# A change to a kernel

A Trainium2 kernel in raw Bass. Each change is traced through the code before it is run; then its result is given, and at the end why.

## The inputs

The reference program's inputs, by name, type and shape:

~~~text
L0_attn_X: float32 [8, 512, 128]
L0_attn_W_KQV: float32 [384, 128]
L0_attn_W_O: float32 [128, 128]
L0_ffn_norm_scale: float32 [128]
L0_ffn_gate_w: float32 [128, 8]
L0_ffn_gate_b: float32 [8]
L0_ffn_mlp1_w: float32 [8, 128, 512]
L0_ffn_mlp1_b: float32 [8, 512]
L0_ffn_mlp2_w: float32 [8, 256, 128]
L0_ffn_mlp2_b: float32 [8, 128]
~~~

## The kernel

This version passes the check below. Parts that the changes do not touch are left out, as marked.

~~~python
from contextlib import ExitStack
import numpy as np
import concourse.bass as bass
from concourse import mybir
F32 = mybir.dt.float32
BF16 = mybir.dt.bfloat16
I32 = mybir.dt.int32
U32 = mybir.dt.uint32
ALU = mybir.AluOpType
ACT = mybir.ActivationFunctionType
AX = mybir.AxisListType
P = 128
B, S, D = 8, 512, 128
H, DH = 16, 8
E, I = 8, 256
NQ = S // P
NT = B * NQ
HG = 4
NG = H // HG
HALF = H // 2
VC = 16
LIMIT, ALPHA, EPS, THETA = 7.0, 1.702, 1e-5, 10000.0
MASKED = -1e30
K_PART = (0, 0, 0, 1, 1, 2)
Q_PART = (0, 1, 2, 0, 1, 0)
MROW = 96
PT_AT = (0, 640, 1024, 512)
PT_COLS = 1280
UNITS = 5
GLU_AT = 5
STEPS = UNITS * H // 2
W1_AT, W2_AT, B2_AT, B1_AT = 0, 2 * I, 2 * I + 2 * D, 2 * I + 2 * D + D // 2
W_COLS = B1_AT + 8
GLU_B, LIN_LO, LIN_HI, LIN_B = (B1_AT + 2 * n for n in range(4))
NF = (B * S * 2) // P + E
LAG = 3
XBUF, FBUF, HBUF, WBUF = 3, 3, LAG, LAG + 1
MASKED_BY_PE = (0, 6, 7)
SELECTS = 3
def every_512(head):
    return bass.AP(tensor=head.tensor, offset=head.offset, ap=[head.ap[0], [512, 3], [1, P]])
def timeline():
    at = {i: [[] for _ in range(STEPS)] for i in range(-2, B + 2)}
    def put(i, k, name, which):
        at[i + k // STEPS][k % STEPS].append((name, which))
    for b in range(B):
        i = b - 2
        q0 = 11 if i >= 0 else 1
        if b >= 2:
            put(i, q0 - 3, "xq", b)
        for c in range(4):
            put(i, q0 + c, "Q", (b, c))
        for name, k in (("sum", 4), ("hi", 5), ("rest", 7), ("mid", 8), ("low", 10), ("parts", 11)):
            put(i, q0 + k, name, b)
        put(i, 25 if i >= 0 else q0 + 12, "stack", (b, 0))
        put(i, 39 if i >= 0 else q0 + 13, "stack", (b, 1))
        for f in range(2):
            k = 20 * (f + 1)
            put(b - 1, k, "msplit", (b, f))
            put(b - 1, k + 2, "mT", (b, f))
            put(b - 1, k + 2, "mout", (b, f))
            put(b - 1, k + 4, "min", (b, f))
        put(b, 5, "xv", b)
        put(b, 7, "V", b)
        for j in range(H // 2):
            if b not in MASKED_BY_PE:
                put(b, 5 * j + 5, "sel", (b, j))
        for g in range(NG):
            for kt in range(NQ):
                put(b, 10 * g + 12 + kt, "pv", (b, g, kt))
            put(b, 10 * g + 16, "oc", (b, g))
            put(b, 10 * g + 18, "OT", (b, g))
        put(b, 50, "AT", b)
        put(b, 52, "WO", b)
    put(-2, 5, "logits", 0)
    put(-2, 6, "rank", 0)
    put(-2, 6, "route", 0)
    put(-2, 8, "wload", 0)
    put(-2, 13, "rowt", 0)
    put(-2, 14, "e2", 0)
    put(-2, 15, "weigh", 0)
    put(-2, 20, "bias", 0)
    put(-1, 30, "bload", 0)
    for n in range(2 * NT):
        put(-1 if n < SCATTER_FIRST else 0, n if n < SCATTER_FIRST else (n - SCATTER_FIRST), "scatter", n)
    for n in range(NF + LAG):
        i, k = 1 + n // SLOTS, (n % SLOTS) * STEPS // SLOTS
        if n < NF:
            put(i, k - 3, "xload", n)
            put(i, k - 1, "wcopy", n)
            put(i, k + 2, "H", n)
            put(i, k + 3, "tanh", n)
            put(i, k + 3, "lift", n)
            put(i, k + GLU_AT, "glu", n)
        put(i, k, "F", n)
        if n >= LAG:
            put(i, k + 1, "yout", n)
    for c in range(B):
        i, k = (6, 10 * c) if c < 4 else (7, 9 * (c - 4))
        for r in range(2 * NQ):
            put(i, k + r, "gather", (c, r))
        put(i, k + 8, "cload", c)
        for m, d in enumerate((9, 10, 11, 12, 14)):
            put(i, k + d, "mix", (c, m))
        put(i, k + 13, "mtanh", c)
        late = (8 - i) * STEPS + 13 if c == B - 1 else k + 8
        put(i, late, "sload", c)
        late = late + 1 if c == B - 1 else k + 15
        put(i, late, "mix", (c, 5))
        put(i, late + 1, "mix", (c, 6))
        put(i, late + 2, "out", c)
    return at
SLOTS = 15
SCATTER_FIRST = 28
TIMELINE = timeline()
RING = ("Q", "V", "F", "H", "OT", "mT", "AT", "WO")
MIX = 7
def ordinals():
    nth, count, ring = {}, {}, []
    for i, steps in TIMELINE.items():
        for step in steps:
            for name, which in step:
                count[name] = count.get(name, 0) + 1
                nth[name, which] = count[name]
                if name in RING:
                    ring.append((name, which))
    return nth, ring
NTH, RING_USERS = ordinals()
RING_AT = {user: n for n, user in enumerate(RING_USERS)}
def steps():
    for i, ks in TIMELINE.items():
        for k, events in enumerate(ks):
            yield i, k, events
def atleast(eng, sem, n):
    if n > 0:
        eng.wait_ge(sem, n)
def build(nc, x_h, wq_h, wv_h, wo_h, cos_h, sin_h, scale_h, gate_w_h, gate_b_h, w1_h, b1_h, w2_h, b2_h, out_h):
    ctx = ExitStack()
    with ctx:
        def sb(name, shape, dt=F32):
            return ctx.enter_context(nc.sbuf_tensor(name, shape, dt))
        def sem(name):
            return ctx.enter_context(nc.semaphore(name))
        xall = sb("xall", [P, NT, D])
        weights = sb("weights", [P, E, W_COLS])
        chosen = xall[:, :, :].rearrange("p t d -> p (t d)")[:, 0:WBUF * W_COLS].rearrange("p (n c) -> p n c", n=WBUF)
        w1, b1 = weights[:, :, W1_AT:W1_AT + 2 * I], weights[:, :, B1_AT:B1_AT + 4]
        b2 = weights[:, :, B2_AT:B1_AT].bitcast(BF16)
# ... lines 149 to 159 left out
        xp = sb("xp", [P, S])
        xs = sb("xs", [P, XBUF, D])
        slot = sb("slot", [P, FBUF, 2 * P])
        glu, lin, tanh_g = (sb(n, [P, HBUF, I]) for n in ("glu", "lin", "tanh_g"))
        hid = lin
        rowmax = sb("rowmax", [P, NQ, H])
# ... lines 166 to 182 left out
        bank = ctx.enter_context(nc.psum_tensor("bank", [P, 8, 512], F32))
        ST_BANK, S_BANK, PV_BANK, RING_BANK = (0, 1), (2, 3), 4, (5, 6, 7)
        LOGIT_BANK, RANK_BANK = S_BANK
        X_AT, Y_AT = slice(0, P), slice(P, 2 * P)
        NE = NT * E
        lg, oh1, oh2, sc1, sc2, posb = (t[:, n, :] for t in (glu, lin, tanh_g) for n in range(2))
        tot, inc, cmpj = (actsT[:, 0:NE], actsT[:, NE:2 * NE], acts[:, 0:NE])
        cbf = acts[:, NE:NE + NE // 2].bitcast(BF16)
        small = slot[:, :, :].rearrange("p a b -> p (a b)")
        desc, jot, onef, v1, v2, nte, cn, e2, p1, idf = (small[:, NT * n:NT * (n + 1)] for n in range(10))
        desc = desc[:, 0:E]
# ... lines 194 to 198 left out
        def cbuf(n):
            return xall[:, NQ * n:NQ * (n + 1), :]
        y_in = [[cbuf(0), cbuf(1)], [cbuf(2), cbuf(3)]]
        x_c, xn_c, s_c, t_c = cbuf(4), cbuf(5), cbuf(6), cbuf(7)
        def dram(name, shape, dt=F32):
            return nc.dram_tensor(name, shape, dt).ap()
        xnT_d = dram("xnT_d", (P, B * S))
        xn_d = dram("xn_d", (B * S, D))
        s_d = dram("s_d", (B * S, D))
        sorted_d = dram("sorted_d", (NF * P, D))
        y_d = dram("y_d", (NF * P, D))
        parts_d = dram("parts_d", (2, 2, 3, DH, H * S), BF16)
        m_d = dram("m_d", (2, 3, HALF * S), BF16)
        b2_d = dram("b2_d", (3, E * D), BF16)
        small_in, big_in = sem("small_in"), sem("big_in")
        ident_made, consts_made, stacks_made = sem("ident_made"), sem("consts_made"), sem("stacks_made")
        zeroed, zero_rows, xn_out, xnT_out, bias_out, bias_in = (sem(n) for n in (
            "zeroed", "zero_rows", "xn_out", "xnT_out", "bias_out", "bias_in"))
        scattered, routed, rows_scaled, weights_made, weights_chosen = (sem(n) for n in (
            "scattered", "routed", "rows_scaled", "weights_made", "weights_chosen"))
        x_in = [sem(f"x_in{n}") for n in range(B)]
        r_dve, sq_done, xnT_copied, e2_done = sem("r_dve"), sem("sq_done"), sem("xnT_copied"), sem("e2_done")
        xnT_ready, logits_ready, ranks_ready = sem("xnT_ready"), sem("logits_ready"), sem("ranks_ready")
        rows_ready = sem("rows_ready")
        st_ready, exp_done, s_ready, max_done = (sem(n) for n in ("st_ready", "exp_done", "s_ready", "max_done"))
        selected, pv_done, o_copied, acts_done = (sem(n) for n in ("selected", "pv_done", "o_copied", "acts_done"))
        recip_done, pv_zeroed = sem("recip_done"), sem("pv_zeroed")
        split_done, m_written = sem("split_done"), [sem(f"m_written{n}") for n in range(2)]
        m_in = [sem(f"m_in{n}") for n in range(2)]
        stack_in = [[sem(f"stack{par}_in{half}") for half in range(2)] for par in range(2)]
        xq_in, xv_in = sem("xq_in"), sem("xv_in")
        roped, qk_sum, hi_done, rest_done, mid_done, low_done, parts_out = (sem(n) for n in (
            "roped", "qk_sum", "hi_done", "rest_done", "mid_done", "low_done", "parts_out"))
        ready = {n: sem(f"{n}_ready") for n in RING}
        mT_copied, v_copied, aT_copied, s_copied, s_out = (sem(n) for n in (
            "mT_copied", "v_copied", "aT_copied", "s_copied", "s_out"))
        xs_in = [sem(f"xs_in{n}") for n in range(XBUF)]
        y_out = [sem(f"y_out{n}") for n in range(FBUF)]
        slot_copied, halves_read, tanh_done, prod_done, hid_done, lin_biased = (sem(n) for n in (
            "slot_copied", "halves_read", "tanh_done", "prod_done", "hid_done", "lin_biased"))
        c_in, s_in, mix_step, mix_tanh, out_done = (sem(n) for n in ("c_in", "s_in", "mix_step", "mix_tanh", "out_done"))
        gathered = [sem("gathered0"), sem("gathered1")]
        reader = {"Q": (roped, 1), "V": (v_copied, 1), "F": (slot_copied, 1), "H": (halves_read, 2),
                  "OT": (acts_done, 1), "mT": (mT_copied, 1), "AT": (aT_copied, 1), "WO": (s_copied, 1)}
        def ring_bank(user):
            return bank[:, RING_BANK[RING_AT[user] % 3], :]
        def st_units(b, k):
            return b * STEPS + k + 1
        block = ctx.enter_context(nc.Block())
        @block.sync
        def _(sp):
            x_rows = x_h.rearrange("(b t p) d -> b p t d", p=P, t=NQ)
            xn_rows = xn_d.rearrange("(b t p) d -> b p t d", p=P, t=NQ)
            s_rows = s_d.rearrange("(b t p) d -> b p t d", p=P, t=NQ)
            out_rows = out_h.rearrange("(b t p) d -> b p t d", p=P, t=NQ)
            for b in range(B):
                sp.dma_start(xall[:, NQ * b:NQ * (b + 1), :], x_rows[b]).then_inc(x_in[b], 16)
            for dst, src in ((wq[:, :], wq_h), (scale[:, :], scale_h), (gate[:, :], gate_w_h), (cos[:, :], cos_h),
                             (sin[:, :], sin_h),
                             (gate_b[:, :], gate_b_h.partition_broadcast(P).rearrange("p a e -> p (a e)")),
                             (wv[:, :], wv_h), (wo[:, :], wo_h), (b1, b1_h.rearrange("p (e n) -> p e n", e=E)), (b2_raw[:, :], b2_h)):
                sp.dma_start(dst, src).then_inc(small_in, 16)
            for b in range(B):
                sp.wait_ge(rows_ready, NQ * (b + 1))
                sp.dma_start(xn_rows[b], xall[:, NQ * b:NQ * (b + 1), :]).then_inc(xn_out, 16)
            for b in range(B):
# ... lines 265 to 270 left out
            for i, k, events in steps():
                for name, a in events:
                    if name == "xv":
                        if a == 0:
                            sp.wait_ge(xnT_out, 16 * B)
                        sp.wait_ge(ready["Q"], NTH["Q", (min(a + 1, B - 1), 3)])
                        sp.dma_start(xp[:, :], xnT_d[:, a * S:(a + 1) * S]).then_inc(xv_in, 16)
                    elif name == "xq":
                        sp.wait_ge(ready["V"], NTH["V", a - 2])
                        sp.dma_start(xp[:, :], xnT_d[:, a * S:(a + 1) * S]).then_inc(xq_in, 16)
                    elif name == "mout":
# ... lines 282 to 297 left out
                    elif name == "stack":
# ... lines 299 to 302 left out
                        else:
                            sp.wait_ge(st_ready, st_units(b - 2, STEPS // 2 * (half + 1) - 1))
                        src, h0 = parts_d[b % 2], half * HALF
                        loads = [(qs, 0, 0, 0, 3), (qs, 24, 0, 0, 2), (qs, 40, 0, 0, 1)]
                        loads += [(ks, DH * r, 1, part, 1) for r, part in enumerate(K_PART)]
                        assert len(loads) == STACK_LOADS
                        for t, row, qk_at, lo, n in loads:
                            sp.dma_start(t[b % 2][row:row + DH * n, h0:h0 + HALF, :],
                                         src[qk_at, lo:lo + n, :, h0 * S:(h0 + HALF) * S].rearrange("c d x -> (c d) x")
                                         ).then_inc(stack_in[b % 2][half], 16)
                    elif name == "wload":
                        sp.dma_start(w1, w1_h.rearrange("p (e n) -> p e n", e=E)).then_inc(big_in, 16)
                        sp.dma_start(weights[:, :, W2_AT:W2_AT + 2 * D], w2_h.rearrange("p (e n) -> p e n", e=E)).then_inc(big_in, 16)
                    elif name == "bload":
# ... lines 317 to 320 left out
                        sp.dma_start(b2[0:3, :, :], b2_d.rearrange("c (e n) -> c e n", e=E)).then_inc(bias_in, 16)
                    elif name == "xload":
                        if a == 0:
                            sp.wait_ge(scattered, 16 * 2 * NT)
                        atleast(sp, ready["F"], a - XBUF + 1)
                        sp.dma_start(xs[:, a % XBUF, :], sorted_d[a * P:(a + 1) * P, :]).then_inc(xs_in[a % XBUF], 16)
                    elif name == "yout":
                        sp.wait_ge(slot_copied, a + 1)
                        sp.dma_start(y_d[(a - LAG) * P:(a - LAG + 1) * P, :], slot[:, a % FBUF, Y_AT]).then_inc(y_out[a % FBUF], 16)
                    elif name == "WO":
                        sp.wait_ge(s_copied, a + 1)
# ... lines 332 to 344 left out
            sp.wait_ge(xn_out, 16 * B)
            for s in range(FBUF):
                sp.wait_ge(y_out[s], 16 * NF // FBUF)
        @block.gpsimd
        def _(pool):
            n_made = [0]
            def made(ins):
                n_made[0] += 1
                ins.then_inc(consts_made, 1)
                return n_made[0]
# ... lines 355 to 371 left out
            made(nc.gpsimd.tensor_copy(identb[:, :], ident[:, :]))
            made(nc.gpsimd.iota(desc, pattern=[[-1, E]], base=E, channel_multiplier=0, allow_small_or_imprecise_dtypes=True))
            made(nc.gpsimd.iota(jot, pattern=[[P, NT]], base=0, channel_multiplier=0, allow_small_or_imprecise_dtypes=True))
            made(nc.gpsimd.iota(tio, pattern=[[1, NF]], base=0, channel_multiplier=0, allow_small_or_imprecise_dtypes=True))
            made(nc.gpsimd.memset(onef, 1.0))
            assert n_made[0] == CONSTS
# ... lines 378 to 387 left out
            for i, k, events in steps():
                for name, a in events:
# ... lines 390 to 404 left out
                    elif name == "low":
                        pool.wait_ge(mid_done, NTH["mid", a])
                        nc.gpsimd.tensor_tensor(parts[:, :, 2, :], qk[:, :, :], parts[:, :, 1, :], ALU.subtract).then_inc(low_done, 1)
                    elif name == "lift":
                        pool.wait_ge(halves_read, 2 * (a + 1))
                        for c in range(2):
                            at = slice(P * c, P * (c + 1))
                            nc.gpsimd.tensor_scalar(lin[:, a % HBUF, at], lin[:, a % HBUF, at],
                                                    chosen[:, a % WBUF, LIN_B + c:LIN_B + c + 1], None,
                                                    ALU.add).then_inc(lin_biased, 1)
                        pool.wait_ge(lin_biased, 2 * (a + 1))
                        nc.gpsimd.tensor_tensor(lin[:, a % HBUF, :], lin[:, a % HBUF, :], glu[:, a % HBUF, :],
                                                ALU.mult).then_inc(prod_done, 1)
                    elif name == "scatter":
# ... lines 419 to 426 left out
                    elif name == "gather":
                        c, r = a
                        if c == 0 and r == 0:
                            pool.wait_ge(scattered, 16 * 2 * NT)
                            for s in range(FBUF):
                                pool.wait_ge(y_out[s], 16 * NF // FBUF)
                        if r == 0 and c >= 2:
                            pool.wait_ge(mix_step, MIX * (c - 1))
# ... lines 435 to 440 left out
        def _(act):
# ... lines 442 to 449 left out
            def exponentials(b, k):
# ... lines 451 to 458 left out
                pt = probs[:, g % 2, :, :]
                src = bank[:, ST_BANK[k % 2], :]
                if u == 4:
                    dst = pt[:, h0:h0 + 2, PT_AT[2]:PT_AT[2] + 256]
                    src = src.rearrange("p (h q) -> p h q", h=2)
                else:
                    lo = 512 * (u % 2)
                    dst = pt[:, h0 + u // 2, lo:lo + 512]
                nc.scalar.activation(dst, src, ACT.Exp, scale=float(DH) ** -0.5).then_inc(exp_done, 1)
            for i, k, events in steps():
                if 0 <= i < B:
                    exponentials(i, k)
                for name, a in events:
                    if name == "oc":
                        b, g = a
                        act.wait_ge(pv_done, NTH["pv", (b, g, NQ - 1)])
                        atleast(act, ready["OT"], NTH["oc", a] - 1)
                        nc.scalar.copy(o_sb[:, :], bank[:, PV_BANK, :]).then_inc(o_copied, 1)
                    elif name == "V":
                        act.wait_ge(ready["V"], NTH["V", a])
                        if a == 0:
                            act.wait_ge(stacks_made, STACK_SETS)
                        else:
                            act.wait_ge(pv_done, NTH["pv", (a - 1, NG - 1, NQ - 1)])
                        nc.scalar.copy(vs[:, :, :, 0:DH], ring_bank((name, a)).rearrange("p (k h d) -> p k h d", k=NQ, h=H)
                                       ).then_inc(v_copied, 1)
                    elif name == "mT":
                        b, f = a
                        act.wait_ge(ready["mT"], NTH["mT", a])
                        atleast(act, m_written[f], 16 * b)
                        nc.scalar.copy(mT[:, f, :], ring_bank((name, a))[0:3 * HALF, 0:256].bitcast(BF16)).then_inc(mT_copied, 1)
                    elif name == "hi":
                        act.wait_ge(qk_sum, NTH["sum", a])
# ... lines 492 to 499 left out
                    elif name == "AT":
                        act.wait_ge(ready["AT"], NTH["AT", a])
                        atleast(act, ready["WO"], a)
                        nc.scalar.copy(actsT[:, :], ring_bank((name, a))).then_inc(aT_copied, 1)
                    elif name == "WO":
                        act.wait_ge(ready["WO"], NTH["WO", a])
                        nc.scalar.copy(s_sb[:, :], ring_bank((name, a))).then_inc(s_copied, 1)
                    elif name == "wcopy":
                        if a == 0:
# ... lines 509 to 511 left out
                            act.wait_ge(scattered, 16 * 2 * NT)
                        if a >= WBUF:
                            act.wait_ge(ready["F"], a)
                        e = act.value_load(expert[0:1, a:a + 1], min_val=0, max_val=E - 1)
                        src = weights[:, :, :].rearrange("p e n -> p (e n)")[:, bass.ds(e * W_COLS, W_COLS)]
                        nc.scalar.copy(chosen[:, a % WBUF, :], src).then_inc(weights_chosen, 1)
                    elif name == "F":
                        act.wait_ge(ready["F"], a + 1)
                        if a - FBUF >= LAG:
                            act.wait_ge(y_out[a % FBUF], 16 * youts(a - FBUF))
                        cols = slot_columns(a)
                        nc.scalar.copy(slot[:, a % FBUF, cols], ring_bank((name, a))[:, cols]).then_inc(slot_copied, 1)
                    elif name == "tanh":
                        act.wait_ge(halves_read, 2 * a + 1)
                        atleast(act, hid_done, a - HBUF + 1)
                        nc.scalar.activation(tanh_g[:, a % HBUF, :], glu[:, a % HBUF, :], ACT.Tanh, scale=ALPHA / 2).then_inc(tanh_done, 1)
                    elif name == "mtanh":
                        act.wait_ge(mix_step, MIX * a + 4)
                        nc.scalar.activation(y_in[a % 2][1], y_in[a % 2][0], ACT.Tanh, scale=0.5).then_inc(mix_tanh, 1)
        @block.vector
        def _(dve):
            n_r = [0]
            def link(ins):
                n_r[0] += 1
                ins.then_inc(r_dve, 1)
                dve.wait_ge(r_dve, n_r[0])
# ... lines 538 to 548 left out
            def rsqrt(dst, n_act):
                dve.wait_ge(sq_done, n_act)
                link(v.reciprocal(dst, sq[:, :]))
                link(v.tensor_tensor(rt[:, :], dst, dst, ALU.mult))
                link(v.tensor_tensor(rt[:, :], rt[:, :], va[:, :], ALU.mult))
                link(v.tensor_scalar(rt[:, :], rt[:, :], -0.5, 1.5, ALU.mult, ALU.add))
                link(v.tensor_tensor(dst, dst, rt[:, :], ALU.mult))
# ... lines 556 to 568 left out
            def te(ap):
                return ap.rearrange("p (t e) -> p t e", e=E)
            def et(ap):
                return ap.rearrange("p (e t) -> p e t", e=E)
            def over_e(ap):
                return ap.unsqueeze(2).to_broadcast([P, NT, E])
            def over_t(ap):
                return ap.unsqueeze(1).to_broadcast([P, NT, E])
            def top(vm, oh):
                link(v.tensor_reduce(vm, te(lg), AX.X, ALU.max))
                link(v.tensor_tensor(te(sc1), te(lg), over_e(vm), ALU.is_ge))
                link(v.tensor_tensor(te(sc1), te(sc1), over_t(desc), ALU.mult))
                link(v.tensor_reduce(idf, te(sc1), AX.X, ALU.max))
                link(v.tensor_tensor(te(oh), over_t(desc), over_e(idf), ALU.is_equal))
# ... lines 583 to 617 left out
            def row_maxima(b, k):
                u, j = k % UNITS, k // UNITS
                hd = 2 * j + u // 2
                dve.wait_ge(s_ready, st_units(b, k))
                src = bank[:, S_BANK[k % 2], :]
                if u == 4:
                    ins = v.tensor_reduce(rowmax[:, 1, 2 * j:2 * j + 2], src.rearrange("p (h k) -> p h k", h=2), AX.X, ALU.max)
                elif u % 2 == 0:
                    ins = v.tensor_reduce(rowmax[:, 3, hd:hd + 1], src, AX.X, ALU.max)
                else:
                    v.tensor_reduce(rowmax[:, 2, hd:hd + 1], src[:, 0:384], AX.X, ALU.max)
                    ins = v.tensor_reduce(rowmax[:, 0, hd:hd + 1], src[:, 384:512], AX.X, ALU.max)
                ins.then_inc(max_done, 1)
            for i, k, events in steps():
                if -1 <= i < B - 1:
                    row_maxima(i + 1, k)
                for name, a in events:
                    if name == "msplit":
                        b, f = a
                        done = 4 * (NTH["msplit", a] - 1)
                        dve.wait_ge(max_done, st_units(b, STEPS // 2 * (f + 1) - 1))
                        if b > 0:
                            dve.wait_ge(ready["mT"], NTH["mT", (b - 1, f)])
                        mx = rowmax[:, :, f * HALF:(f + 1) * HALF]
                        nm = msplit[:, f, :, :, :]
# ... lines 643 to 649 left out
                    elif name == "route":
                        route()
                    elif name == "rowt":
                        dve.wait_ge(xn_out, 16 * B)
                        dve.wait_ge(xnT_ready, B)
                        for t in range(NT):
                            v.tensor_scalar(xall[:, t, :], xall[:, t, :], rr[:, t:t + 1], None, ALU.mult).then_inc(rows_scaled, 1)
                    elif name == "weigh":
                        dve.wait_ge(e2_done, 1)
                        link(v.tensor_scalar(p1, e2, 1.0, None, ALU.add))
                        link(v.reciprocal(p1, p1))
                        link(v.tensor_scalar(wts[:, 0, :], p1, 0.5, None, ALU.mult))
                        link(v.tensor_tensor(wts[:, 1, :], wts[:, 0, :], e2, ALU.mult))
                    elif name == "bias":
                        dve.wait_ge(big_in, 32)
                        v.tensor_scalar(w1, w1, scale[:, 0:1], None, ALU.mult)
                        lin_b = b1[:, :, 2:4]
                        v.tensor_scalar(weights[:, :, LIN_HI:LIN_HI + 2], lin_b, -1.0, LIMIT, ALU.mult, ALU.add)
                        link(v.tensor_scalar(weights[:, :, LIN_B:LIN_B + 2], lin_b, 1.0, None, ALU.add))
                        link(v.tensor_scalar(weights[:, :, LIN_LO:LIN_LO + 2], lin_b, -1.0, -LIMIT, ALU.mult, ALU.add))
                        link(v.tensor_scalar(b2_raw[:, :], b2_raw[:, :], 2.0, None, ALU.mult))
                        link(v.tensor_copy(b2_parts[:, 0, :], b2_raw[:, :]))
                        link(v.tensor_tensor(b2_raw[:, :], b2_raw[:, :], b2_parts[:, 0, :], ALU.subtract))
                        link(v.tensor_copy(b2_parts[:, 1, :], b2_raw[:, :]))
                        v.tensor_tensor(b2_parts[:, 2, :], b2_raw[:, :], b2_parts[:, 1, :], ALU.subtract).then_inc(weights_made, 1)
                    elif name == "Q":
                        b, c = a
                        dve.wait_ge(ready["Q"], NTH["Q", a])
                        if c == 0:
                            atleast(dve, low_done, b)
                        dst, tab = ((qk, cos), (qk_sin, sin))[c % 2]
                        v.tensor_tensor(dst[:, c // 2, :], ring_bank((name, a)), tab[:, :], ALU.mult).then_inc(roped, 1)
                    elif name == "H":
                        src = ring_bank((name, a))
                        w = chosen[:, a % WBUF, :]
                        dve.wait_ge(ready["H"], a + 1)
                        for c in range(2):
                            ins = v.tensor_scalar(glu[:, a % HBUF, P * c:P * (c + 1)], src[:, P * c:P * (c + 1)],
                                                  w[:, GLU_B + c:GLU_B + c + 1], LIMIT, ALU.add, ALU.min)
                        ins.then_inc(halves_read, 1)
                        for c in range(2):
                            ins = v.tensor_scalar(lin[:, a % HBUF, P * c:P * (c + 1)], src[:, I + P * c:I + P * (c + 1)],
                                                  w[:, LIN_LO + c:LIN_LO + c + 1], w[:, LIN_HI + c:LIN_HI + c + 1],
                                                  ALU.max, ALU.min)
                        ins.then_inc(halves_read, 1)
                    elif name == "glu":
                        dve.wait_ge(tanh_done, a + 1)
                        dve.wait_ge(prod_done, a + 1)
                        v.scalar_tensor_tensor(hid[:, a % HBUF, :], tanh_g[:, a % HBUF, :], 1.0, lin[:, a % HBUF, :],
                                               ALU.add, ALU.mult).then_inc(hid_done, 1)
                    elif name == "OT":
                        b, g = a
                        dve.wait_ge(ready["OT"], NTH["OT", a])
                        o4 = ring_bank((name, a)).rearrange("p (t c r) -> p t c r", t=NQ, c=HG)
                        v.reciprocal(recip[:, :, :], o4[:, :, :, DH]).then_inc(recip_done, 1)
                        dve.wait_ge(recip_done, NTH["OT", a])
                        atleast(dve, s_out, 16 * b)
                        dst = acts[:, :].rearrange("p (t g c d) -> p t g c d", t=NQ, g=NG, c=HG)[:, :, g, :, :]
                        v.tensor_tensor(dst, o4[:, :, :, 0:DH], recip[:, :, :].unsqueeze(3).to_broadcast([P, NQ, HG, DH]),
                                        ALU.mult).then_inc(acts_done, 1)
                    elif name == "mix":
                        c, m = a
                        y1, y2 = y_in[c % 2]
                        if m in (0, 1):
                            wt = wts[:, m, NQ * c:NQ * (c + 1)].unsqueeze(2).to_broadcast([P, NQ, D])
                            dve.wait_ge(gathered[c % 2], 16 * 2 * NQ * (c // 2 + 1))
                            ins = v.tensor_tensor((y1, y2)[m], (y1, y2)[m], wt, ALU.mult)
                        else:
                            dve.wait_ge(mix_step, MIX * c + m)
                        if m == 2:
                            ins = v.tensor_tensor(y1, y1, y2, ALU.add)
                        elif m == 3:
                            dve.wait_ge(c_in, 32 * (c + 1))
# ... lines 723 to 732 left out
                        ins.then_inc(mix_step, 1)
        @block.tensor
        def _(pe):
            pe.wait_ge(ident_made, 2)
            for b in range(B):
# ... lines 738 to 740 left out
                for t in range(NQ):
                    ins = nc.tensor.transpose(bank[:, b % 4, P * t:P * (t + 1)], xall[:, NQ * b + t, :], ident[:, :])
                ins.then_inc(xnT_ready, 1)
            def score_keys_by_queries(b, k):
                u, j, par = k % UNITS, k // UNITS, b % 2
                ha, hb = 2 * j, 2 * j + 1
                if k in (0, STEPS // 2):
                    pe.wait_ge(m_in[k // (STEPS // 2)], 16 * (b + 1))
                atleast(pe, exp_done, st_units(b, k) - 2)
                out = bank[:, ST_BANK[k % 2], :]
# ... lines 751 to 753 left out
                for n, (h, kt, col) in enumerate(todo):
                    w = S - P * kt
                    ins = nc.tensor.matmul(out[:, col:col + w], ks[par][:, h, P * kt:P * (kt + 1)],
                                           qs[par][:, h, P * kt:S], start=(n == 0 or not by_pe), stop=not by_pe,
                                           skip_group_check=by_pe)
                if by_pe:
# ... lines 760 to 763 left out
                    eye = identb[:, :].unsqueeze(1).to_broadcast([P, len(todo), P])
                    ins = nc.tensor.matmul(dst, mask2[:, 0, :], eye, start=False, stop=True, skip_group_check=True)
                ins.then_inc(st_ready, 1)
            def score_queries_by_keys(b, k):
                u, j, par = k % UNITS, k // UNITS, b % 2
                ha, hb = 2 * j, 2 * j + 1
                if k in (0, STEPS // 2):
                    pe.wait_ge(stack_in[b % 2][k // (STEPS // 2)], STACK_LOADS * 16 * (b // 2 + 1))
                if b == 0 and k == 0:
                    pe.wait_ge(routed, 1)
# ... lines 774 to 777 left out
                for n, (h, qt, col) in enumerate(todo):
                    w = P * (qt + 1)
                    nc.tensor.matmul(out[:, col:col + w], qs[par][0:MROW, h, P * qt:P * (qt + 1)],
                                     ks[par][0:MROW, h, 0:w], start=(n == 0), stop=False, skip_group_check=True)
                if u == 4:
                    dst, m = out.rearrange("p (h k q) -> p h k q", h=2, k=2)[:, :, 1, :], mask2[:, :, :]
                elif u % 2:
                    dst, m = out[:, 256:512].rearrange("p (k q) -> p k q", k=2), mask2[:, :, :]
                else:
                    dst, m = out[:, 384:512], mask2[:, 0, :]
                nc.tensor.matmul(dst, identb[:, :], m, start=False, stop=True, skip_group_check=True).then_inc(s_ready, 1)
            for i, k, events in steps():
                if 0 <= i < B:
                    score_keys_by_queries(i, k)
                if -1 <= i < B - 1:
                    score_queries_by_keys(i + 1, k)
                for name, a in events:
                    if name == "logits":
                        pe.wait_ge(xnT_copied, B)
                        pe.wait_ge(r_dve, R_GATE)
                        for t in range(NT):
                            ins = nc.tensor.matmul(bank[:, LOGIT_BANK, E * t:E * (t + 1)], xnT[:, P * t:P * (t + 1)], gate[:, :],
                                                   start=True, stop=True)
                        ins.then_inc(logits_ready, 1)
                    elif name == "rank":
                        pe.wait_ge(r_dve, R_CNT)
                        nc.tensor.matmul(bank[:, RANK_BANK, 0:NE], ltri[:, :], cbf, start=True, stop=True)
                        nc.tensor.matmul(bank[:, RANK_BANK, NE:2 * NE], onesb[:, :], cbf, start=True, stop=True).then_inc(ranks_ready, 1)
                    elif name == "pv":
                        b, g, kt = a
                        if kt == 0:
                            if b in MASKED_BY_PE:
                                pe.wait_ge(exp_done, st_units(b, 2 * UNITS * (g + 1) - 1))
                            else:
                                pe.wait_ge(selected, SELECTS * NTH["sel", (b, 2 * g + 1)])
                            atleast(pe, o_copied, NTH["oc", (b, g)] - 1)
                            if g == 0:
                                pe.wait_ge(v_copied, b + 1)
                                if b == 0:
                                    pe.wait_ge(pv_zeroed, 1)
                        w = S - P * kt
                        for c in range(HG):
                            ins = nc.tensor.matmul(bank[32 * c:32 * c + VC, PV_BANK, P * kt:S], vs[:, kt, HG * g + c, :],
                                                   probs[:, g % 2, c, PT_AT[kt]:PT_AT[kt] + w],
                                                   start=(kt == 0), stop=(kt == NQ - 1), skip_group_check=True)
                        ins.then_inc(pv_done, 1)
                    if name not in RING:
                        continue
                    if RING_AT[name, a] >= 3:
                        before = RING_USERS[RING_AT[name, a] - 3]
                        seen, signals = reader[before[0]]
                        pe.wait_ge(seen, signals * NTH[before])
                    dst = ring_bank((name, a))
                    if name == "Q":
                        b, c = a
                        if b < 2:
                            pe.wait_ge(xnT_copied, b + 1)
                            if b == 0 and c == 0:
                                pe.wait_ge(small_in, 16 * SMALL_LOADS)
                            src = xnT[:, b * S:(b + 1) * S]
                        else:
                            pe.wait_ge(xq_in, 16 * NTH["xq", b])
                            src = xp[:, :]
                        ins = nc.tensor.matmul(dst, wq[:, P * c:P * (c + 1)], src, start=True, stop=True)
                    elif name == "V":
                        pe.wait_ge(xv_in, 16 * (a + 1))
                        for t in range(NQ):
                            ins = nc.tensor.matmul(dst[:, P * t:P * (t + 1)], xp[:, P * t:P * (t + 1)], wv[:, :], start=True, stop=True)
                    elif name == "mT":
                        pe.wait_ge(split_done, 4 * NTH["msplit", a])
                        for t in range(NQ):
                            ins = nc.tensor.transpose(dst.bitcast(BF16)[0:3 * HALF, P * t:P * (t + 1)],
                                                      msplit[:, a[1], t, :, :].rearrange("p c h -> p (c h)"), identb[:, :])
                    elif name == "OT":
                        pe.wait_ge(o_copied, NTH["oc", a])
                        for t in range(NQ):
                            ins = nc.tensor.transpose(dst[:, P * t:P * (t + 1)], o_sb[:, P * t:P * (t + 1)], ident[:, :])
                    elif name == "AT":
                        pe.wait_ge(acts_done, NTH["OT", (a, NG - 1)])
                        for t in range(NQ):
                            ins = nc.tensor.transpose(dst[:, P * t:P * (t + 1)], acts[:, P * t:P * (t + 1)], ident[:, :])
                    elif name == "WO":
                        pe.wait_ge(aT_copied, a + 1)
                        for t in range(NQ):
                            ins = nc.tensor.matmul(dst[:, P * t:P * (t + 1)], actsT[:, P * t:P * (t + 1)], wo[:, :], start=True, stop=True)
                    elif name == "F":
                        if a == 0:
                            pe.wait_ge(weights_chosen, 1)
                        if a >= LAG:
                            pe.wait_ge(hid_done, a - LAG + 1)
                            w = chosen[:, (a - LAG) % WBUF, :]
                            for c in range(2):
                                nc.tensor.matmul(dst[:, Y_AT], hid[:, a % HBUF, P * c:P * (c + 1)],
                                                 w[:, W2_AT + D * c:W2_AT + D * (c + 1)], start=(c == 0), stop=False)
                            ins = nc.tensor.matmul(dst[:, Y_AT], ones3[:, :], w[:, B2_AT:B1_AT].bitcast(BF16), start=False, stop=True)
                        if a < NF:
                            pe.wait_ge(xs_in[a % XBUF], 16 * (a // XBUF + 1))
                            ins = nc.tensor.transpose(dst[:, X_AT], xs[:, a % XBUF, :], ident[:, :])
                    elif name == "H":
                        pe.wait_ge(slot_copied, a + 1)
                        pe.wait_ge(weights_chosen, a + 1)
                        w = chosen[:, a % WBUF, :]
                        for c in range(2 * I // P):
                            ins = nc.tensor.matmul(dst[:, P * c:P * (c + 1)], w[:, P * c:P * (c + 1)], slot[:, a % FBUF, X_AT],
                                                   start=True, stop=True)
                    ins.then_inc(ready[name], 1)
SMALL_LOADS, STACK_LOADS = 10, 9
CONSTS, STACK_SETS = 12, 9
R_VAR, R_MS, R_GATE, R_CNT, R_TOP, R_RANKS = 3, 11, 12, 31, 32, 40
def slot_columns(n):
    return slice(0 if n < NF else P, P if n < LAG else 2 * P)
def youts(n):
    return len(range(n, LAG - 1, -FBUF))
def rope_tables():
    inv = (1.0 / np.float32(THETA) ** (np.arange(0, DH, 2, dtype=np.float32) / np.float32(DH))).astype(np.float32)
    f = np.arange(S, dtype=np.float32)[None, :] * inv[:, None]
    cos, sin = np.cos(f.astype(np.float64)), np.sin(f.astype(np.float64))
    cos = np.repeat(cos, 2, axis=0)
    sin = np.stack([-sin, sin], axis=1).reshape(DH, S)
    return tuple(np.ascontiguousarray(np.repeat(t, H, axis=0).astype(np.float32)) for t in (cos, sin))
def kernel(L0_attn_X, L0_attn_W_KQV, L0_attn_W_O, L0_ffn_norm_scale, L0_ffn_gate_w, L0_ffn_gate_b,
           L0_ffn_mlp1_w, L0_ffn_mlp1_b, L0_ffn_mlp2_w, L0_ffn_mlp2_b):
    import concourse.bacc as _bacc
    from concourse.bass_utils import run_bass_kernel_spmd as _run
    c = np.ascontiguousarray
    wt = np.asarray(L0_attn_W_KQV)
    order = np.array([h * DH + d for d in range(DH) for h in range(H)])
    swapped = np.array([h * DH + (d ^ 1) for d in range(DH) for h in range(H)])
    wk, wqm, wvm = wt[0:D], wt[D:2 * D], wt[2 * D:3 * D]
    wq = np.concatenate([wqm[order], wqm[swapped], wk[order], wk[swapped]], axis=0).T
    w1 = np.asarray(L0_ffn_mlp1_w).reshape(E, D, I, 2).transpose(1, 0, 3, 2).reshape(D, E * 2 * I)
    b1 = np.asarray(L0_ffn_mlp1_b).reshape(E, 2, P, 2).transpose(2, 0, 3, 1).reshape(P, E * 4)
    w2 = np.asarray(L0_ffn_mlp2_w).reshape(E, 2, P, D).transpose(2, 0, 1, 3).reshape(P, E * 2 * D)
    cos, sin = rope_tables()
    arrays = {
        "x": np.asarray(L0_attn_X).reshape(B * S, D), "wq": wq, "wv": wvm.T, "wo": np.asarray(L0_attn_W_O).T,
        "cos_t": cos, "sin_t": sin, "norm_scale": np.asarray(L0_ffn_norm_scale).reshape(D, 1),
# ... lines 915 to 919 left out
    aps = [nc.dram_tensor("in_" + n, a.shape, mybir.dt.from_np(a.dtype), kind="ExternalInput").ap() for n, a in arrays.items()]
    out = nc.dram_tensor("out", (B * S, D), F32, kind="ExternalOutput").ap()
# ... lines 922 to 925 left out
~~~

## The check

Each version is built for the chip and then run in the instruction-level simulator with its race detector on. The run must end, and the outputs must be finite and agree with the reference within bounds. A version can fail by a data race, a semaphore race, a deadlock, NaN or inf, wrong values, a read of memory that it has not written, or a refusal by the build. The simulator fills memory that was never written with NaN and refuses most reads of bytes that still belong to an earlier tile. The race detector takes semaphore waits and drains, with what follows from them, as order. Queue order serves between TensorE's matmuls and transposes, except in the row-tile case below; on another engine it does not order a compute instruction's write after an earlier compute instruction's read, whatever the distance. It also counts as data races, when nothing orders them, two engines on one PSUM bank and 32-partition quadrant, reads included; two matmuls from different row tiles of one tiling mode into one bank and quadrant; and two Pool instructions in which different Q7 cores both read or both write the same 16 partitions, the cores being counted from each operand's start partition. A wait on an engine's compute instruction covers its earlier compute instructions. Most reads of SBUF or PSUM bytes last written under another tensor's name are refused, padding included.

## Change 1, to the kernel above

~~~diff
--- before.py
+++ after.py
@@ -27,14 +27,18 @@
 PT_AT = (0, 640, 1024, 512)
 PT_COLS = 1280
 UNITS = 5
-GLU_AT = 5
+H_AT = 2
+TANH_AT = 4
+LIFT_AT = 4
+GLU_AT = 6
+XLOAD_AHEAD = 5
 STEPS = UNITS * H // 2
 W1_AT, W2_AT, B2_AT, B1_AT = 0, 2 * I, 2 * I + 2 * D, 2 * I + 2 * D + D // 2
 W_COLS = B1_AT + 8
 GLU_B, LIN_LO, LIN_HI, LIN_B = (B1_AT + 2 * n for n in range(4))
 NF = (B * S * 2) // P + E
 LAG = 3
-XBUF, FBUF, HBUF, WBUF = 3, 3, LAG, LAG + 1
+XBUF, FBUF, HBUF, WBUF = 6, 3, LAG, LAG + 1
 MASKED_BY_PE = (0, 6, 7)
 SELECTS = 3
 def every_512(head):
@@ -43,6 +47,8 @@
     at = {i: [[] for _ in range(STEPS)] for i in range(-2, B + 2)}
     def put(i, k, name, which):
         at[i + k // STEPS][k % STEPS].append((name, which))
+    def first(i, k, name, which):
+        at[i + k // STEPS][k % STEPS].insert(0, (name, which))
     for b in range(B):
         i = b - 2
         q0 = 11 if i >= 0 else 1
@@ -86,11 +92,12 @@
     for n in range(NF + LAG):
         i, k = 1 + n // SLOTS, (n % SLOTS) * STEPS // SLOTS
         if n < NF:
-            put(i, k - 3, "xload", n)
+            put(i, k - XLOAD_AHEAD, "xload", n)
             put(i, k - 1, "wcopy", n)
-            put(i, k + 2, "H", n)
-            put(i, k + 3, "tanh", n)
-            put(i, k + 3, "lift", n)
+            put(i, k + H_AT, "H", n)
+            first(i, k + H_AT + 1, "H2", n)
+            put(i, k + TANH_AT, "tanh", n)
+            put(i, k + LIFT_AT, "lift", n)
             put(i, k + GLU_AT, "glu", n)
         put(i, k, "F", n)
         if n >= LAG:
@@ -679,8 +686,8 @@
                             atleast(dve, low_done, b)
                         dst, tab = ((qk, cos), (qk_sin, sin))[c % 2]
                         v.tensor_tensor(dst[:, c // 2, :], ring_bank((name, a)), tab[:, :], ALU.mult).then_inc(roped, 1)
-                    elif name == "H":
-                        src = ring_bank((name, a))
+                    elif name == "H2":
+                        src = ring_bank(("H", a))
                         w = chosen[:, a % WBUF, :]
                         dve.wait_ge(ready["H"], a + 1)
                         for c in range(2):
@@ -821,6 +828,12 @@
                                                    probs[:, g % 2, c, PT_AT[kt]:PT_AT[kt] + w],
                                                    start=(kt == 0), stop=(kt == NQ - 1), skip_group_check=True)
                         ins.then_inc(pv_done, 1)
+                    elif name == "H2":
+                        w, dst = chosen[:, a % WBUF, :], ring_bank(("H", a))
+                        for c in range(2, 4):
+                            ins = nc.tensor.matmul(dst[:, P * c:P * (c + 1)], w[:, P * c:P * (c + 1)], slot[:, a % FBUF, X_AT],
+                                                   start=True, stop=True)
+                        ins.then_inc(ready["H"], 1)
                     if name not in RING:
                         continue
                     if RING_AT[name, a] >= 3:
@@ -877,9 +890,10 @@
                         pe.wait_ge(slot_copied, a + 1)
                         pe.wait_ge(weights_chosen, a + 1)
                         w = chosen[:, a % WBUF, :]
-                        for c in range(2 * I // P):
-                            ins = nc.tensor.matmul(dst[:, P * c:P * (c + 1)], w[:, P * c:P * (c + 1)], slot[:, a % FBUF, X_AT],
-                                                   start=True, stop=True)
+                        for c in range(2):
+                            nc.tensor.matmul(dst[:, P * c:P * (c + 1)], w[:, P * c:P * (c + 1)], slot[:, a % FBUF, X_AT],
+                                             start=True, stop=True)
+                        continue
                     ins.then_inc(ready[name], 1)
 SMALL_LOADS, STACK_LOADS = 10, 9
 CONSTS, STACK_SETS = 12, 9
~~~

### Trace

1. Diff, hunk by hunk.
   - Constants: `H_AT = 2`, `TANH_AT = 4`, `LIFT_AT = 4`, `GLU_AT` 5 to 6, `XLOAD_AHEAD = 5`, and `XBUF` 3 to 6. This changes tensor `xs` and the list `xs_in`.
   - `timeline`: new `first`, which inserts at index 0.
   - Slot loop: `xload` moves from k-3 to k-5, tanh and lift from k+3 to k+4, glu to k+6. `H` stays at k+2, and `H2` goes first in step k+3.
   - Vector: the reader of the H bank now runs at event `H2`, using `ring_bank(("H", a))`.
   - Tensor, new `H2`: columns 256:512 of the H bank, and the increment of `ready["H"]`.
   - Tensor, `H`: columns 0:256 only, then `continue`.

2. Schedule numbers. STEPS = 40 and NF = 64 + 8 = 72. k for n%15 = 0..14 is 0, 2, 5, 8, 10, 13, 16, 18, 21, 24, 26, 29, 32, 34, 37, and three slots always span 8 steps. For n = 0 (i = 1): `xload` at at[0][35], `wcopy` at at[0][39], F 0, H 2, H2 3, tanh and lift 4, glu 6, F(3) at 8. For n = 71 (i = 5, k = 29): H 31, H2 32, lift 33, glu 35, F(74) at 37.

3. Does the ring deadlock because H stays unsignalled until H2? A user three places after H waits for `halves_read`, which needs `ready["H"]`, which only H2 raises. A third ring user between H and H2 would therefore be fatal. Within a step, the b loop's events (Q, V, OT, mT, AT, WO) are appended before the slot loop runs, so they precede H. In the slot loop H(n) is appended before F(n+1), and F(n+1) shares the step only when the gap is 2. H2(n) is at index 0 of step k+3, and later `put` calls append behind it. At most one ring user lies between.
   - First trip: step 2 holds mT, H(0), F(1); step 3 starts with H2(0).
   - Middle, i = 2: step 10 holds AT(1), H(18), F(19). Step 11 holds H2(18), then Q(4,0), which waits for AT's copy. WO(1) at step 12 is the first to reuse H(18)'s bank.
   - n = 14: H at step 39, H2 at step 0 of the next i, ahead of the msplit there and of F(15).
   No third user arrives, so no such cycle forms.

4. Does DVE reach H2's read without needing later PE work? At step k+3 it first runs `row_maxima(i + 1, k)`, whose scores PE issues at the start of that same step, and PE then issues H2. Earlier DVE events, Q or OT, need PE work from earlier positions. Part of the score functions is left out; their printed waits are on `exp_done` and stack loads, not on H. Closed on the printed lines.

5. Bank contents. H waits for the reader of the user three before, then writes columns 0:256; H2 writes 256:512 with no ring wait of its own. Can another engine be in the bank in between? The previous reader has already finished, and the new reader waits `ready["H"]` a + 1, incremented by H2's second matmul. The Trainium skill's PSUM page says matmuls start and complete in program order, so that signal covers H's two matmuls as well. Every one of the four has start and stop True on its own columns, so the bank-wide clearing of written bits by H2 costs no partial sum: the data stay and nothing accumulates. Interleaved F accumulation is in another bank.

6. Operands of H2. It reads `chosen[:, a % WBUF, :]` and `slot[:, a % FBUF, X_AT]`; H earlier on PE waited `weights_chosen` and `slot_copied` at a + 1. Could ACT overwrite either before H2 finishes? F's copy into slot a%3 is F(a+3), which waits `ready["F"]` a + 4; PE issues that at k+8, after H2 at k+3. `wcopy(a+4)` waits `ready["F"]` a + 4 too, thus F(a+3), which also waited `hid_done` a + 1 and so covers lift and both DVE uses of chosen. Both reads are protected.

7. DVE writes at H2(a). glu[a%3] was last read by tanh(a-3) and lift(a-3). glu(a-3), at k_a - 2 on DVE, waited `tanh_done` and `prod_done` a - 2, so both are finished. lin[a%3] was last read by PE in F(a) as hid; F(a) precedes H2(a) on PE, and `ready["H"]` carries it. DVE's own read of lin in glu(a-3) is ordered by `hid_done` into F(a) and back through the same signal. No overlap remains.

8. tanh, lift and glu. tanh(a) at k+4 waits `halves_read` 2a + 1, the first increment of H2(a), one step earlier. Its `hid_done` wait, a - 2, is met by glu(a-3) at k_a - 2. lift waits 2a + 2 and keeps its `lin_biased` wait before the product. glu at k+6 waits both results, and F(a+3) at k+8 waits `hid_done` a + 1. For F(3): hid_done 1 from step 6. For F(74): hid_done 72 from step 35, and PE needs it at 37. The shift by a step closes no cycle.

9. xs with six buffers. `xload(a)` waits `ready["F"]` a - 5, which is F(a-6), the last reader of that buffer. `xload(6)` waits 1; `xload(71)` waits 66. F(a) waits `xs_in[a % 6]` 16*(a//6+1): 16 for a = 0, 32 for a = 6, 192 for a = 71. Can two DMAs share one semaphore in flight? No: the second is issued only after F(a-6) consumed the first's full 16. F(a-6) lies at k_a - 16, well before the load at k_a - 5.

10. Does the earlier first load stall SP wrongly? `xload(0)` at at[0][35] waits `scattered` 16*64. Scatter 63 lies at step 63 - 28 = 35 of i = 0, appended before the slot loop. The SP work behind xload(0), such as the stack at 39, feeds later steps; the stack for (1,1) went out at i = -1. Scatter's own waits are left out, but it already preceded step 37, and the SP events between 35 and 37 in i = 0 are only other loads of xs. `xload(1)` at 37 and `xload(2)` at 0 follow without more scatter dependence. It drains.

11. Semaphore counts and space. `reader["H"]` expects 2 per H: DVE still increments twice per slot, and NTH["H"] counts H, not H2. `ready["H"]` rises once per slot, reaching 72. Three semaphores are added to the list. xs grows by 3*128*4 = 1536 bytes per partition; declarations are partly left out, so the total cannot be formed. The aliases in `slot` and `xall` keep their sizes.

12. Tail. The last H2 is at i = 5 step 32, the last F at 37, and gathers start at i = 6 after waiting all `y_out` totals, 16*24 each. The chosen region under cbuf is finished through F by then.

13. Weighing. No fault was found. The riskiest new access is H2's late write into a ring bank; it closes by `first(i, k + H_AT + 1, "H2", n)` with at most one ring user between, and by `ins.then_inc(ready["H"], 1)` placed after the second pair. What remains is the small space growth and the unprinted lines. The forecast is a pass.

Verdict before the run: it passes the check (chance of passing: 91 in 100).

### Result

The version passed the check.

## Why change 1 passed

A near version failed with a data race:

~~~text
PsumBankConflict: PSUM bank conflict (core 0): DVE READ(bank) and the earlier PE WRITE(bank) both use PSUM bank 5, partitions 0-31, and nothing orders them: the earlier instruction is PE instruction #496 and engine DVE is only synchronized with PE instructions through #488.
Prior Instruction I-7312 :  PE Matmult out=[dt.float32@bank_set+2944:[[4096, 128], [1, 128]]] in=[dt.float32@slot_set:[[768, 128], [1, 128]], dt.float32@xall_set+384:[[4096, 128], [1, 128]]] start_tensor_calc=True stop_tensor_calc=True tile_size=(128, 128) tile_position=(0, 0)  update:S[lin_ready]++1
[cut]
~~~

From that version to this one (the hunks that bear on the fault; 3 others are left out):

~~~diff
--- before.py
+++ after.py
@@ -688,6 +687,6 @@
                         dst, tab = ((qk, cos), (qk_sin, sin))[c % 2]
                         v.tensor_tensor(dst[:, c // 2, :], ring_bank((name, a)), tab[:, :], ALU.mult).then_inc(roped, 1)
-                    elif name == "H":
-                        src = ring_bank((name, a))
+                    elif name == "H2":
+                        src = ring_bank(("H", a))
                         w = chosen[:, a % WBUF, :]
                         dve.wait_ge(ready["H"], a + 1)
@@ -696,8 +695,4 @@
                                                   w[:, GLU_B + c:GLU_B + c + 1], LIMIT, ALU.add, ALU.min)
                         ins.then_inc(halves_read, 1)
-                    elif name == "G":
-                        src = ring_bank(("H", a))
-                        w = chosen[:, a % WBUF, :]
-                        dve.wait_ge(lin_ready, a + 1)
                         for c in range(2):
                             ins = v.tensor_scalar(lin[:, a % HBUF, P * c:P * (c + 1)], src[:, I + P * c:I + P * (c + 1)],
@@ -834,10 +829,10 @@
                                                    start=(kt == 0), stop=(kt == NQ - 1), skip_group_check=True)
                         ins.then_inc(pv_done, 1)
-                    elif name == "G":
+                    elif name == "H2":
                         w, dst = chosen[:, a % WBUF, :], ring_bank(("H", a))
                         for c in range(2, 4):
                             ins = nc.tensor.matmul(dst[:, P * c:P * (c + 1)], w[:, P * c:P * (c + 1)], slot[:, a % FBUF, X_AT],
                                                    start=True, stop=True)
-                        ins.then_inc(lin_ready, 1)
+                        ins.then_inc(ready["H"], 1)
                     if name not in RING:
                         continue
@@ -897,6 +892,7 @@
                         w = chosen[:, a % WBUF, :]
                         for c in range(2):
-                            ins = nc.tensor.matmul(dst[:, P * c:P * (c + 1)], w[:, P * c:P * (c + 1)], slot[:, a % FBUF, X_AT],
-                                                   start=True, stop=True)
+                            nc.tensor.matmul(dst[:, P * c:P * (c + 1)], w[:, P * c:P * (c + 1)], slot[:, a % FBUF, X_AT],
+                                             start=True, stop=True)
+                        continue
                     ins.then_inc(ready[name], 1)
 SMALL_LOADS, STACK_LOADS = 10, 9
~~~

The easiest thing to break was the PSUM bank that one slot's four H matmuls now fill in two visits. PE writes columns 0:256 at `H`, runs other work, and writes 256:512 at `H2`. DVE must stay out of the bank until the second visit ends. Three lines keep it out: `continue` after the first pair, `ins.then_inc(ready["H"], 1)` after the second, and DVE's `dve.wait_ge(ready["H"], a + 1)`, now under `H2`, before both halves are read.

The near version raised `ready["H"]` after the first pair. DVE read the glu columns at once, while `G` still had to write the lin columns; only the lin read waited for `lin_ready`. Its message names a PE write at `bank_set+2944`. That is 5*512 + 384, so the c = 3 matmul in bank 5, updating `lin_ready`. DVE was synchronized only through #488 and the write is #496. The DVE instruction is not printed; likely it is the glu read.

Disjoint columns do not help. The rule, in the message and in the Trainium skill's PSUM page, goes by bank and 32-partition quadrant, reads included.

The delayed signal would deadlock if the third ring user after H came before `H2`. `first(i, k + H_AT + 1, "H2", n)` leaves at most F(n+1) between them.

The trace in hindsight. Step 5 decided it: the reader waits for an increment placed after the second pair, and PE order covers the first. Step 3 rightly closed the new deadlock risk.

Step 4 is false in "their printed waits are on `exp_done` and stack loads": the score functions also print waits on `m_in` and, for b = 0 and k = 0, on `routed`. None of these depends on the same slot's H.

The other recounted numbers stand: `xs_in` 192, `hid_done` 72, `y_out` 16*24, and 1536 bytes more.

Steps 4, 10 and 11 rested partly on left-out lines: the score functions, scatter's own waits, and the space total. The pass settles these for the simulator and the build; no chip run is shown.

To carry over. When one PSUM bank's matmuls are split into two visits, check that no other engine's wait for that bank can be met before the last visit, even for columns already written, unless TensorE waits for that engine's access before its next visit or the two use different 32-partition quadrants, and that no ring user waiting on the delayed signal is issued between the visits.
